# A change to a kernel

A Trainium2 kernel in raw Bass. Each change is traced through the code before it is run; then its result is given, and at the end why.

## The inputs

From the reference program:

~~~python
kernel_name = 'mk_gps_d1_gnn_r16_95bb1b'
~~~

The reference program's inputs, by name, type and shape:

~~~text
x: float32 [3125, 256]
src: int32 [100000]
dst: int32 [100000]
edge_attr_16: float32 [100000, 16]
L0_gnn_W_l: float32 [256, 256]
L0_gnn_b_l: float32 [256]
L0_gnn_W_r: float32 [256, 256]
L0_gnn_b_r: float32 [256]
L0_gnn_W_e: float32 [256, 16]
L0_gnn_att: float32 [4, 64]
L0_gnn_bias: float32 [256]
L0_mix_Wq: float32 [4, 256, 256]
L0_mix_Wk: float32 [4, 256, 256]
L0_mix_Wv: float32 [4, 256, 256]
L0_mix_Wo: float32 [4, 256, 256]
L0_mix_bo: float32 [4, 256]
L0_mix_ln1_g: float32 [4, 256]
L0_mix_ln1_b: float32 [4, 256]
L0_mix_W1: float32 [4, 256, 1024]
L0_mix_b1: float32 [4, 1024]
L0_mix_W2: float32 [4, 1024, 256]
L0_mix_b2: float32 [4, 256]
L0_mix_ln2_g: float32 [4, 256]
L0_mix_ln2_b: float32 [4, 256]
L0_ffn_Wr: float32 [256, 8]
L0_ffn_W1s: float32 [256, 1024]
L0_ffn_b1s: float32 [1024]
L0_ffn_W2s: float32 [1024, 256]
L0_ffn_b2s: float32 [256]
L0_ffn_W1p: float32 [8, 256, 1024]
L0_ffn_b1p: float32 [8, 1024]
L0_ffn_W2p: float32 [8, 1024, 256]
L0_ffn_b2p: float32 [8, 256]
~~~

## The kernel

This version passes the check below. Parts that the changes do not touch are left out, as marked.

~~~python
from contextlib import ExitStack
import numpy as np
import concourse.bass as bass
from concourse import mybir
F32 = mybir.dt.float32
I32 = mybir.dt.int32
U32 = mybir.dt.uint32
ALU = mybir.AluOpType
ACT = mybir.ActivationFunctionType
AX = mybir.AxisListType
N, D = 3125, 256
P = 125
NT = N // P
GT = 5
NG = NT // GT
GN = GT * P
KC = D // 128
# ... lines 18 to 22 left out
NTE = -(-E // TE)
# ... lines 24 to 26 left out
GH = 4
HD = D // GH
GW = HD + 2
GD = GH * GW
IG = 4
BSTEPS = 7
# ... lines 33 to 46 left out
WEIGH, SUM, ADD = 10, 11, 12
AHEAD = 3
SLOPE = 0.2
LOW = -float(2 ** 100)
MH, MD = 8, 32
FF = 1024
# ... lines 53 to 59 stand in the diff
        self._nc, self._all = nc, {}
    def __getitem__(self, name):
        if name not in self._all:
            self._all[name] = self._nc.alloc_semaphore(name=name)
# ... lines 64 to 72 left out
def layer_norm(v, s, tag, n, src, dst, st, mv, ve, rstd):
    v.sem_inc(s[tag + "_seen"], 1)
    for j in range(GT):
        v.bn_stats(st[:, j, :], src(j)).then_inc(s[tag + "_stats"], 1)
    v.wait_ge(s[tag + "_stats"], GT * n + GT)
    v.sem_inc(s[tag + "_seen"], 1)
    for j in range(GT):
        v.bn_aggr(mv[:, j, :], st[:, j, :]).then_inc(s[tag + "_aggr"], 1)
    v.wait_ge(s[tag + "_aggr"], GT * n + GT)
    v.tensor_scalar(ve[:, :], mv[:, :, 1], EPS, None, ALU.add).then_inc(s[tag + "_vareps"], 1)
    v.wait_ge(s[tag + "_rstd"], n + 1)
    for j in range(GT):
        v.tensor_scalar(dst(j), src(j), mv[:, j, 0:1], rstd[:, j:j + 1],
                        ALU.subtract, ALU.mult).then_inc(s[tag + "_out"], 1)
def rstd_side(p, s, tag, n, ve, rstd, mhalf):
    p.wait_ge(s[tag + "_vareps"], n + 1)
    p.tensor_tensor(rstd[:, :], ve[:, :], mhalf[:, :], ALU.pow).then_inc(s[tag + "_rstd"], 1)
def all_stats(v, s, tag, src, st, mv, ve, ready=None):
    for t in range(NT):
        if ready and t % GT == 0:
            ready(t // GT)
        v.bn_stats(st[:, t, :], src(t)).then_inc(s[tag + "_stats"], 1)
    v.wait_ge(s[tag + "_stats"], NT)
    for t in range(NT):
        v.bn_aggr(mv[:, t, :], st[:, t, :]).then_inc(s[tag + "_aggr"], 1)
    v.wait_ge(s[tag + "_aggr"], NT)
    v.tensor_scalar(ve[:, :], mv[:, :, 1], EPS, None, ALU.add).then_inc(s[tag + "_vareps"], 1)
    v.wait_ge(s[tag + "_rstd"], 1)
def normalised(v, s, tag, g, src, dst, mv, rstd):
    for t in range(g * GT, (g + 1) * GT):
        v.tensor_scalar(dst(t), src(t), mv[:, t, 0:1], rstd[:, t:t + 1], ALU.subtract, ALU.mult).then_inc(s[tag + "_out"], 1)
def row(x, g, j):
    return x[:, g * GT + j, :] if isinstance(g, int) else x[:, bass.ds(g * GT + j, 1), :].rearrange("p a d -> p (a d)")
def picked(a, l):
    if isinstance(l, int):
        return a[l]
    return a[bass.ds(l, 1)].rearrange("a b c -> (a b) c" if len(a.shape) == 3 else "a b -> (a b)")
def mixer(nc, s, XS, ident, w, xg_d, x, xn_d, sums_d, xx_d):
    with ExitStack() as c:
        def sb(name, shape, dt=F32):
            return c.enter_context(nc.sbuf_tensor(name, shape, dt))
# ... lines 114 to 126 stand in the diff
        w2 = sb("m_w2", [128, FC, D])
        ln1 = sb("m_ln1", [128, 2, KC])
        ln2 = sb("m_ln2", [128, 2, KC])
        b1 = sb("m_b1", [128, FC])
        bias = sb("m_bias", [P, 2, D])
        ones = sb("m_ones", [128, 128])
        st = sb("m_st", [P, GT, 6])
        mv = sb("m_mv", [P, GT, 2])
# ... lines 135 to 154 stand in the diff
        pH = ps("m_pH", [128, 4, 512])
        pO0 = ps("m_pO0", [128, 512])
# ... lines 157 to 170 stand in the diff
            def load_attn(l):
                for i, name in enumerate(("Wq", "Wk", "Wv")):
                    sp.dma_start(wqkv[:, :, i * D:(i + 1) * D], chunked(picked(w[name], l))).then_inc(s["m_attn_w"], 16)
                sp.dma_start(wo[:, :, :], chunked(picked(w["Wo"], l))).then_inc(s["m_attn_w"], 16)
                sp.dma_start(ln1[:, 0, :], picked(w["ln1_g"], l)).then_inc(s["m_attn_w"], 16)
                sp.dma_start(ln1[:, 1, :], picked(w["ln1_b"], l)).then_inc(s["m_attn_w"], 16)
# ... lines 177 to 186 left out
            with sp.Fori(0, DEPTH - 1) as l:
                sp.wait_ge(s["m_o_out"], PER_O * l + OUT_ATTN(NG - 2) + GT + 2)
                load_attn(l + 1)
                sp.wait_ge(s["m_o_out"], PER_O * l + PER_O + 2)
                load_ff(l + 1)
        @block.gpsimd
        def _(p):
            p.memset(mhalf[:, :], -0.5).then_inc(s["m_const"], 1)
            p.memset(ones[:, :], 1.0).then_inc(s["m_const"], 1)
# ... lines 196 to 202 stand in the diff
            def parts_of(g):
                rows = slice(g * GN, (g + 1) * GN) if isinstance(g, int) else bass.ds(g * GN, GN)
                for n, a in enumerate((x, xn_d, sums_d)):
                    p.dma_start(parts[:, n, :, :], a[rows, :].rearrange("(t p) d -> p t d", p=P)).then_inc(s["m_parts"], 16)
            def summed(g, n):
                p.wait_ge(s["m_parts"], 48 * n + 48)
                p.sem_inc(s["m_seen"], 1)
                p.tensor_tensor(parts[:, 0, :, :], parts[:, 0, :, :], parts[:, 1, :, :], ALU.add).then_inc(s["m_sum"], 1)
                p.wait_ge(s["m_sum"], 2 * n + 1)
                p.tensor_tensor(parts[:, 0, :, :], parts[:, 0, :, :], parts[:, 2, :, :], ALU.add).then_inc(s["m_sum"], 1)
                p.wait_ge(s["m_sum"], 2 * n + 2)
# ... lines 214 to 233 stand in the diff
        @block.tensor
        def _(pe):
            def cols(g, j):
                return slice((g * GT + j) * P, (g * GT + j + 1) * P) if isinstance(g, int) else bass.ds((g * GT + j) * P, P)
            def transposes(n, src, ready, count, outs):
                pe.wait_ge(s[ready], count)
                pe.wait_ge(s["m_t_out"], n + 1)
                pe.wait_ge(s["m_o_out"], outs + 2)
                for k in range(KC):
# ... lines 243 to 273 stand in the diff
                    o = pO[(j + parity) % 2][0:P, :]
                    if (j + parity) % 2:
                        pe.wait_ge(s["m_t_out"], t_out + 1)
                    pe.wait_ge(s["m_o_out"], PER_O * l + base + j + 1)
# ... lines 278 to 280 left out
            def attn_out(l, g, base, parity):
                t_out = PER_T * l + FILL_Q[4] + 1 if g < 2 else T2(l, g - 1) + 1
                out_rows(l, base, parity, lambda k, j: HT[:, k, cols(g, j)], MO, KC, t_out)
            def mlp_out(l, g, base, parity):
                pe.wait_ge(s["m_gelu"], FC * (NG * l + g) + FC + 2)
                out_rows(l, base, parity, lambda k, j: HID[:, k, j * P:(j + 1) * P], w2, FC,
                         T2(l, min(g + 1, NG - 1)) + 1)
            def hidden(l, g):
                pe.wait_ge(s["m_t_out"], T2(l, g) + 2)
                for f in range(FC):
                    b = 2 * (f % 2)
                    pe.wait_ge(s["m_gelu"], FC * (NG * l + g) + f + 1)
                    for h, (at, n) in enumerate(HALVES):
                        for k in range(KC):
                            ins = pe.matmul(pH[:, b + h, 0:n], w1[:, k, f * 128:(f + 1) * 128], H2[:, k, at:at + n],
                                            start=(k == 0), stop=(k == KC - 1))
                    ins.then_inc(s["m_hid"], 1)
            pe.wait_ge(s["m_const"], 3)
# ... lines 299 to 331 stand in the diff
                for m in range(KC):
                    pe.wait_ge(s["m_o_out"], PER_O * l + m + 1)
                    pe.matmul(pO[m], CT[:, m, :], wo[:, m, :], start=True, stop=True).then_inc(s["m_o_full"], 1)
# ... lines 335 to 365 stand in the diff
                    for f in range(FC):
                        b = 2 * (f % 2)
                        a.wait_ge(s["m_hid"], FC * (NG * l + g) + f + 1)
                        for h, (at, n) in enumerate(HALVES):
                            ins = a.activation(HID[:, f, at:at + n], pH[:, b + h, 0:n], ACT.Gelu, bias=b1[:, f:f + 1])
                        ins.then_inc(s["m_gelu"], 1)
        @block.vector
        def _(v):
            def norm(n, src, dst):
                layer_norm(v, s, "m_ln", n, src, dst, st, mv, ve, rstd)
            def out_transposed(n, dst, ln=None):
                v.wait_ge(s["m_t_full"], n + 1)
                for k in range(KC):
                    o = dst(k).rearrange("p (j q) -> p j q", j=GT)
                    i = pT[:, GT * k:GT * k + GT, 0:P]
                    if ln is None:
                        ins = v.tensor_copy(o, i)
                    else:
                        ins = v.tensor_scalar(o, i, ln[:, 0, k:k + 1], ln[:, 1, k:k + 1], ALU.mult, ALU.add)
# ... lines 385 to 417 stand in the diff
                v.wait_ge(s["m_biased"], 2 * NG * l + n + 1)
                v.sem_inc(s["m_bias_seen"], 1)
                for j in range(GT):
                    v.wait_ge(s["m_o_full"], PER_O * l + base + j + 1)
                    x = row(XS, g, j)
                    v.tensor_tensor(x, x, pO[(j + parity) % 2][0:P, :], ALU.add).then_inc(s["m_o_out"], 1)
# ... lines 424 to 479 stand in the diff
                    v.tensor_scalar(MO[:, m, :], pO[m], rk[:, m:m + 1], None, ALU.mult).then_inc(s["m_o_out"], 1)
# ... lines 481 to 496 stand in the diff
                with v.Fori(1, NG - 1) as g:
# ... lines 498 to 504 stand in the diff
    with ExitStack() as keep:
        def kept(name, shape, dt=F32):
            return keep.enter_context(nc.sbuf_tensor(name, shape, dt))
# ... lines 508 to 512 left out
        with ExitStack() as c:
# ... lines 514 to 520 left out
            st = c.enter_context(nc.sbuf_tensor("p_st", [P, NT, 6], F32))
            mv = c.enter_context(nc.sbuf_tensor("p_mv", [P, NT, 2], F32))
            ve = c.enter_context(nc.sbuf_tensor("p_ve", [P, NT], F32))
            rstd = c.enter_context(nc.sbuf_tensor("p_rstd", [P, NT], F32))
            mhalf = c.enter_context(nc.sbuf_tensor("p_mhalf", [P, NT], F32))
            pT = c.enter_context(nc.psum_tensor("p_pT", [128, 12, 128], F32))
            pP = c.enter_context(nc.psum_tensor("p_pP", [128, 2, 2, 512], F32))
            def sb(name, shape, dt=F32):
                return c.enter_context(nc.sbuf_tensor(name, shape, dt))
# ... lines 530 to 568 left out
            def _(sp):
                sp.dma_start(ends_i[:, 0, :], g["dstT"][0:1, 0:NTE].broadcast_to([NW, NTE])).then_inc(s["i_ends"], 16)
                sp.dma_start(ends_i[:, 1, :], g["dstT"][TE - 1:TE, 0:NTE].broadcast_to([NW, NTE])).then_inc(s["i_ends"], 16)
                for q in range(2):
                    sp.dma_start(XS[:, q * GT:(q + 1) * GT, :], x[q * GN:(q + 1) * GN, :].rearrange("(t p) d -> p t d", p=P)).then_inc(s[f"p_x{q}"], 16)
# ... lines 574 to 591 left out
                sp.dma_start(xn_d.rearrange("(t p) d -> p t d", p=P), XS[:, :, :]).then_inc(s["p_stored"], 16)
# ... lines 593 to 620 left out
            def _(a):
                for q in range(2, NG):
                    a.dma_start(XS[:, q * GT:(q + 1) * GT, :], x[q * GN:(q + 1) * GN, :].rearrange("(t p) d -> p t d", p=P)).then_inc(s[f"p_x{q}"], 16)
# ... lines 624 to 631 left out
            def _(p):
                p.memset(mhalf[:, :], -0.5).then_inc(s["p_const"], 1)
# ... lines 634 to 645 left out
                for k in range(CH):
                    at = bass.IndirectOffsetOnAxis(ap=tile_i[:, k:k + 1], axis=0)
                    p.indirect_dma_start(out=dst_i[:, k, :], out_offset=None, in_=g["dst"], in_offset=at).then_inc(s["i_dst"], 16)
                    p.indirect_dma_start(out=src_i[:, k, :], out_offset=None, in_=g["src"], in_offset=at).then_inc(s["i_src"], 16)
                    if k == 4:
                        rstd_side(p, s, "p_ln", 0, ve, rstd, mhalf)
                for k in range(CH):
                    at = bass.IndirectOffsetOnAxis(ap=tile_i[:, k:k + 1], axis=0)
# ... lines 654 to 658 left out
            def _(pe):
# ... lines 660 to 662 left out
                pe.matmul(pN[:, NW:2 * NW], wide[:, 0, :], ident[0:NW, 0:NW], start=True, stop=True)
                pe.matmul(pN[:, 2 * NW:3 * NW], wide[:, 1, :], ident[0:NW, 0:NW], start=True, stop=True).then_inc(s["i_tab"], 1)
                for q in range(NG):
# ... lines 666 to 668 left out
                    for k in range(KC):
                        for j in range(GT):
                            ins = pe.transpose(pT[:, GT * k + j, 0:P], XS[:, GT * q + j, k * 128:(k + 1) * 128], ident[0:P, 0:P])
# ... lines 672 to 675 left out
                for w in range(NW):
# ... lines 677 to 684 left out
                    if 0 <= n < 2 * CH:
# ... lines 686 to 689 left out
                        pe.transpose(pX[n % 2], t[:, n % CH, :], ident[:, :]).then_inc(s["i_x"], 1)
                pe.wait_ge(s["i_any"], 2)
                pe.transpose(pN[0:2 * CH, 0:128], anyb[:, :, :].rearrange("p n c -> p (n c)"), ident[:, :]).then_inc(s["i_any_turned"], 1)
            @block.vector
            def _(v):
# ... lines 695 to 705 left out
                then(v.tensor_reduce(counts[:, :], below[:, :, :], AX.X, ALU.add))
# ... lines 707 to 709 left out
                v.tensor_scalar(wide[:, 0, :], one28[:, :], nitems[:, 0:1], None, ALU.mult).then_inc(s["i_wide"], 1)
                v.tensor_scalar(wide[:, 1, :], one28[:, :], counts[:, 1:2], None, ALU.mult).then_inc(s["i_wide"], 1)
# ... lines 712 to 733 left out
                for t in range(NT):
                    if t % GT == 0:
                        v.wait_ge(s[f"p_x{t // GT}"], 16)
                    v.bn_stats(st[:, t, :], XS[:, t, :]).then_inc(s["p_ln_stats"], 1)
                v.wait_ge(s["p_ln_stats"], NT)
                for t in range(NT):
                    v.bn_aggr(mv[:, t, :], st[:, t, :]).then_inc(s["p_ln_aggr"], 1)
                v.wait_ge(s["p_ln_aggr"], NT)
                v.tensor_scalar(ve[:, :], mv[:, :, 1], EPS, None, ALU.add).then_inc(s["p_ln_vareps"], 1)
# ... lines 743 to 763 left out
                v.tensor_tensor(dl[:, :, :], dst_f[:, :, :], base[:, :].unsqueeze(2).broadcast_to([128, CH, TE]), ALU.subtract).then_inc(s["i_dl"], 1)
                v.wait_ge(s["p_linear"], 1)
                half = by_head(attx[:, :])
                beside = (ok[:, 1, :, :], dst_f[:, :, :])
                def between(w):
# ... lines 769 to 775 left out
                    elif w == 3:
                        v.wait_ge(s["i_inside"], 2)
                        v.tensor_tensor(ok[:, 0, :, :], ok[:, 0, :, :], ok[:, 1, :, :], ALU.mult).then_inc(s["i_inside"], 1)
                    elif w == 4:
                        v.wait_ge(s["i_inside"], 3)
                        v.wait_ge(s["i_next"], 1)
                        v.tensor_tensor(ok[:, 0, :, :], ok[:, 0, :, :], dst_f[:, :, :], ALU.mult).then_inc(s["i_key"], 1)
# ... lines 783 to 799 left out
                    elif FLAGS + 2 <= w < FLAGS + 4:
                        n = w - FLAGS - 2
                        v.wait_ge(s["i_unlike"], n + 1)
                        v.tensor_scalar(beside[n], beside[n], LOW, None, ALU.mult).then_inc(s["i_breaks"], 1)
# ... lines 804 to 819 left out
        with ExitStack() as mid:
            ACC = mid.enter_context(nc.sbuf_tensor("g_acc", [WN, NW, MW], F32))
            with ExitStack() as c:
                def sb(name, shape, dt=F32):
                    return c.enter_context(nc.sbuf_tensor(name, shape, dt))
# ... lines 825 to 842 left out
                OH = sb("b_oh", [TE, 2, IG, WN])
# ... lines 844 to 946 left out
                def _(pe):
                    def slot(i, base, t):
# ... lines 949 to 1009 left out
                        elif tau == 4:
                            pe.wait_ge(s["c_fade"], n)
                            row = OH[0:1, (t - SUM) % 2, 0, :]
# ... lines 1013 to 1018 left out
                def _(a):
                    def slot(i, base, t):
# ... lines 1021 to 1030 left out
                        if exists(base, t, -WEIGH):
                            ts = (t - WEIGH) % RING
                            of, m = PCX[:, ts // BSTEPS, :, :, :], M[:, t % 2, :, :]
                            first = IG * (ts % BSTEPS)
# ... lines 1035 to 1150 left out
            with ExitStack() as c:
                def sb(name, shape, dt=F32):
                    return c.enter_context(nc.sbuf_tensor(name, shape, dt))
# ... lines 1154 to 1159 left out
                S = sb("e_s", [WN, NW, D])
# ... lines 1161 to 1232 left out
                def _(v):
# ... lines 1234 to 1273 left out
                    for n in range(2):
                        at = slice(n * HALF, (n + 1) * HALF)
                        half = S[:, at, :]
                        hd = half.rearrange("p w (h d) -> p w h d", h=GH)
                        summed = ACC[:, at, 0:GD].rearrange("p w (h d) -> p w h d", h=GH)[:, :, :, 0:HD]
# ... lines 1279 to 1285 left out
BS = 256
# ... lines 1287 to 1290 left out
def experts(nc, s, XS, ident, w, out, xg_d, y_d, xx_d):
    with ExitStack() as c:
        def sb(name, shape, dt=F32):
            return c.enter_context(nc.sbuf_tensor(name, shape, dt))
        def ps(name, shape):
            return c.enter_context(nc.psum_tensor(name, shape, F32))
        HT = sb("f_ht", [128, KC, N])
# ... lines 1298 to 1303 left out
        HID = sb("f_hid", [128, 2, FC, BS])
# ... lines 1305 to 1310 left out
        ones = sb("f_ones", [P, P])
        st = sb("f_st", [P, NT, 6])
        mv = sb("f_mv", [P, NT, 2])
        ve = sb("f_ve", [P, NT])
        rstd = sb("f_rstd", [P, NT])
        mhalf = sb("f_mhalf", [P, NT])
# ... lines 1317 to 1335 left out
        before = sb("f_before", [P, BLOCKS, EXPERTS])
# ... lines 1337 to 1341 left out
        pH = ps("f_pH", [128, 4, 512])
# ... lines 1343 to 1359 left out
        def _(sp):
# ... lines 1361 to 1373 left out
            for g in range(NG):
                tiles, nodes = slice(g * GT, (g + 1) * GT), slice(g * GN, (g + 1) * GN)
# ... lines 1376 to 1554 left out
        def _(v):
# ... lines 1556 to 1563 left out
            def whole(g):
                tiles = XS[:, g * GT:(g + 1) * GT, :]
# ... lines 1566 to 1682 left out
def gps_layer(nc, a, out):
    with ExitStack() as c:
        zone = c.enter_context(nc.sbuf_tensor("XS", [128, NT * D], F32))
        XS = zone[0:P, :].rearrange("p (t d) -> p t d", d=D)
        ident = c.enter_context(nc.sbuf_tensor("ident", [128, 128], F32))
# ... lines 1688 to 1712 left out
def laid_out(inputs):
    a = {n: np.asarray(v) for n, v in inputs.items()}
    tiles = NTE + 1
# ... lines 1716 to 1745 left out
~~~

## The check

Each version is built for the chip and then run in the instruction-level simulator with its race detector on. The run must end, and the outputs must be finite and agree with the reference within bounds. A version can fail by a data race, a semaphore race, a deadlock, NaN or inf, wrong values, a read of memory that it has not written, or a refusal by the build. The simulator fills memory that was never written with NaN and refuses most reads of bytes that still belong to an earlier tile.

## Change 1, to the kernel above

~~~diff
--- before.py
+++ after.py
@@ -53,7 +53,6 @@
 FC = FF // 128
 QK_SCALE = float(MD) ** -0.25
 EPS = 1e-5
-LOWEST = -3.0e38
 CONSTS = 2
 class Names:
     def __init__(self, nc):
@@ -114,13 +113,13 @@
         def ps(name, shape):
             return c.enter_context(nc.psum_tensor(name, shape, F32))
         KK = sb("m_kk", [P, NT, D])
-        VV = sb("m_vv", [P, NT, D])
+        KE = sb("m_ke", [P, NT, D])
         HT = sb("m_ht", [128, KC, N])
         H2 = sb("m_h2", [128, KC, GN])
         N2 = sb("m_n2", [P, GT, D])
         HID = sb("m_hid", [128, FC, GN])
         QE = sb("m_qe", [P, 2, GT, D])
-        QN = sb("m_qn", [P, GT, D])
+        QH = HID[0:P, :, :].rearrange("p f n -> p (f n)")[:, 0:3 * GT * D].rearrange("p (g j d) -> p g j d", g=3, d=D)
         wqkv = sb("m_wqkv", [128, KC, 3 * D])
         wo = sb("m_wo", [128, KC, D])
         w1 = sb("m_w1", [128, KC, FF])
@@ -135,20 +134,23 @@
         ve = sb("m_ve", [P, GT])
         rstd = sb("m_rstd", [P, GT])
         mhalf = sb("m_mhalf", [P, NT])
-        st0 = sb("m_st0", [P, NT, 6])
-        mv0 = sb("m_mv0", [P, NT, 2])
-        ve0 = sb("m_ve0", [P, NT])
-        rstd0 = sb("m_rstd0", [P, NT])
+        st0 = sb("m_st0", [P, NG - 1, GT, 6])
+        mv0 = sb("m_mv0", [P, NG - 1, GT, 2])
+        ve0 = sb("m_ve0", [P, NG - 1, GT])
+        rstd0 = sb("m_rstd0", [P, NG - 1, GT])
         zero = sb("m_zero", [128, D])
         parts = sb("m_parts", [P, 3, GT, D])
-        qmax = sb("m_qmax", [P, GT, MH])
-        qsum = sb("m_qsum", [P, GT * MH])
-        qrec = sb("m_qrec", [P, GT * MH])
+        qmax = sb("m_qmax", [P, GT * MH])
+        qsum = sb("m_qsum", [P, NG, GT * MH])
+        qrec = sb("m_qrec", [P, NG, GT * MH])
         KM = sb("m_kmax", [P, D])
-        KG = sb("m_kgroup", [P, D])
+        KG = sb("m_kgroup", [P, 2, D])
         KS = sb("m_ksum", [P, GT, D])
+        KX = KS
         kcol = sb("m_kcol", [128, KC])
         kdiag = sb("m_kdiag", [128, KC, 128])
+        KH = sb("m_kh", [128, KC, D])
+        KB = sb("m_kb", [128, KC, D])
         CT = sb("m_ct", [128, KC, 128])
         rk = sb("m_rk", [128, KC])
         MO = sb("m_mo", [128, KC, D])
@@ -157,14 +159,21 @@
         pT = ps("m_pT", [128, 12, 128])
         pO = (pO0[:, 0:D], pT[:, 10:12, :].rearrange("p a b -> p (a b)"))
         block = c.enter_context(nc.Block())
+        def queries(g):
+            return QE[:, g, :, :] if g < 2 else QH[:, g - 2, :, :]
+        def by_heads(a):
+            return a.rearrange("p j (h d) -> p (j h) d", h=MH)
         PER_T, PER_O = 15, 52
-        FILL_Q = (4, 6, 7, 8, 9)
-        FILL_LN1 = (0, 1, 2, 3, 5)
+        FILL_LN1 = (0, 1, 2, 3, 4)
+        FILL_Q = (5, 6, 7, 8, 9)
+        LN1_DONE = (5, 15, 25, 35, 40)
+        TILES = 2 * NT
+        ROWS_OF = lambda u: (u + 2) % 4
         T2 = lambda l, g: PER_T * l + 10 + g
         OUT_FIRST, OUT_LAST = 2, 47
         OUT_ATTN = lambda g: 7 + 10 * g
         OUT_MLP = lambda g: 12 + 10 * g
-        KM_STEPS = NG + 1
+        KX_STEPS = NG + 2
         ATTN_DMAS, FF_DMAS = 7, 6
         @block.sync
         def _(sp):
@@ -196,7 +205,8 @@
             p.memset(CT[:, :, :], 0.0).then_inc(s["m_const"], 1)
             p.memset(zero[:, :], 0.0).then_inc(s["m_zero"], 1)
             p.wait_ge(s["m_const"], 3)
-            rstd_side(p, s, "m_ln0", 0, ve0, rstd0, mhalf)
+            for g in range(NG - 1):
+                rstd_side(p, s, "m_ln0", g, ve0[:, g, :], rstd0[:, g, :], mhalf[:, 0:GT])
             p.wait_ge(s["m_zero"], 1)
             p.dma_start(xg_d.rearrange("(c p) d -> p c d", p=128),
                         zero[:, :].unsqueeze(1).broadcast_to([128, xg_d.shape[0] // 128, D])).then_inc(s["m_zeroed"], 16)
@@ -214,20 +224,33 @@
                 p.sem_inc(s["m_seen"], 1)
                 rows = slice(g * GN, (g + 1) * GN) if isinstance(g, int) else bass.ds(g * GN, GN)
                 p.dma_start(xx_d[rows, :].rearrange("(t p) d -> p t d", p=P), parts[:, 0, :, :]).then_inc(s["m_xx"], 16)
-            parts_of(NG - 1)
-            summed(NG - 1, 0)
-            p.wait_ge(s["m_xx"], 16)
+            parts_of(0)
+            summed(0, 0)
             with p.Fori(0, DEPTH) as l:
+                rstd_side(p, s, "m_ln", 2 * NG * l, ve, rstd, mhalf[:, 0:GT])
                 p.wait_ge(s["m_xx"], 16 * l + 16)
                 p.sem_inc(s["m_seen"], 1)
-                parts_of(l)
-                summed(l, l + 1)
-                for g in range(1, NG):
+                parts_of(l + 1)
+                def q_norm(g):
+                    p.wait_ge(s["m_qrec"], NG * l + g + 1)
+                    q = by_heads(queries(g))
+                    p.tensor_tensor(q, q, qrec[:, g, :].unsqueeze(2).broadcast_to([P, GT * MH, MD]), ALU.mult).then_inc(s["m_qn"], 1)
+                def k_sum(g):
                     p.wait_ge(s["m_kexp"], NG * l + g + 1)
                     if g > 1:
                         p.wait_ge(s["m_ks"], (NG - 1) * l + g - 1)
-                    p.tensor_tensor(KS[:, :, :], KK[:, 0:GT, :] if g == 1 else KS[:, :, :], KK[:, g * GT:(g + 1) * GT, :], ALU.add).then_inc(s["m_ks"], 1)
-                with p.Fori(0, 2 * NG) as n:
+                    p.tensor_tensor(KS[:, :, :], KE[:, 0:GT, :] if g == 1 else KS[:, :, :], KE[:, g * GT:(g + 1) * GT, :], ALU.add).then_inc(s["m_ks"], 1)
+                q_norm(0)
+                k_sum(1)
+                q_norm(1)
+                k_sum(2)
+                summed(l + 1, l + 1)
+                q_norm(2)
+                k_sum(3)
+                q_norm(3)
+                k_sum(4)
+                q_norm(4)
+                with p.Fori(1, 2 * NG) as n:
                     rstd_side(p, s, "m_ln", 2 * NG * l + n, ve, rstd, mhalf[:, 0:GT])
             p.wait_ge(s["m_xx"], 16 * NG)
             p.wait_ge(s["m_zeroed"], 16)
@@ -243,31 +266,41 @@
                     for j in range(GT):
                         ins = pe.transpose(pT[:, GT * k + j, 0:P], src(j)[:, k * 128:(k + 1) * 128], ident[0:P, 0:P])
                 ins.then_inc(s["m_t_full"], 1)
-            def qkv(l, g, tiles):
+            def projected(l, n, g, tiles):
+                if n == 0:
+                    pe.wait_ge(s["m_t_out"], PER_T * l + FILL_LN1[g] + 2)
                 for j in tiles:
-                    t = NT * l + g * GT + j
-                    b = 2 * ((g * GT + j) % 2)
-                    pe.wait_ge(s["m_qkv_act"], t + (g == 0 and j == 0))
-                    pe.wait_ge(s["m_qkv_dve"], t + (g == 0 and j == 0))
+                    u = NT * n + g * GT + j
+                    if u >= 4:
+                        pe.wait_ge(s["m_kq_act"], TILES * l + u - 3)
                     for k in range(KC):
-                        pe.matmul(pH[0:P, b, 0:256], HT[:, k, cols(g, j)], wqkv[:, k, 0:256], start=(k == 0), stop=(k == KC - 1))
-                    for k in range(KC):
-                        ins = pe.matmul(pH[0:P, b + 1, 0:512], HT[:, k, cols(g, j)], wqkv[:, k, 256:768],
+                        ins = pe.matmul(pH[0:P, ROWS_OF(u), 0:D], HT[:, k, cols(g, j)], wqkv[:, k, (1 - n) * D:(2 - n) * D],
                                         start=(k == 0), stop=(k == KC - 1))
-                    ins.then_inc(s["m_qkv_full"], 1)
-            def context(l, g, first, last):
+                    ins.then_inc(s["m_kq_full"], 1)
+            def context(l, g, first, last, q_turned):
                 pe.wait_ge(s["m_kexp"], NG * l + g + 1)
                 for j in range(GT):
                     f, e = first and j == 0, last and j == GT - 1
-                    k_, v_ = row(KK, g, j), row(VV, g, j)
+                    n_, k_ = row(KK, g, j), row(KE, g, j)
+                    for m in range(KC):
+                        ins = pe.matmul(pH[:, m, 0:D], n_[:, m * 128:(m + 1) * 128], k_, start=f, stop=e)
+                if last:
+                    ins.then_inc(s["m_moment"], 1)
+                    pe.wait_ge(s["m_kq_act"], TILES * l + TILES)
+                    pe.wait_ge(s["m_ks"], (NG - 1) * l + NG - 1)
+                    for j in range(GT):
+                        ins = pe.matmul(pH[:, 2, 0:D], ones[0:P, :], KS[:, j, :], start=(j == 0), stop=(j == GT - 1))
+                    ins.then_inc(s["m_ksums"], 1)
+                    q_turned(NG - 1)
+                    for m in range(KC):
+                        for j in range(GT):
+                            pe.matmul(pO0[:, m:m + 1], KS[:, j, m * 128:(m + 1) * 128], ones[0:P, 0:1], start=(j == 0), stop=(j == GT - 1))
+                    pe.wait_ge(s["m_kh"], KC * l + KC)
                     for m in range(KC):
                         half = slice(m * 128, (m + 1) * 128)
-                        pe.matmul(pH[:, m, 0:128], v_[:, half], k_[:, half], start=f, stop=e)
-                if last:
-                    pe.wait_ge(s["m_ks"], (NG - 1) * l + NG - 1)
-                    for m in range(KC):
-                        for j in range(GT):
-                            ins = pe.matmul(pH[:, 2 + m, 0:1], KS[:, j, m * 128:(m + 1) * 128], ones[0:P, 0:1], start=(j == 0), stop=(j == GT - 1))
+                        for k in range(KC):
+                            ins = pe.matmul(pH[:, 3, half], wqkv[:, k, 512 + m * 128:512 + (m + 1) * 128], KH[:, k, half],
+                                            start=(k == 0), stop=(k == KC - 1))
                     ins.then_inc(s["m_ctx"], 1)
             def out_rows(l, base, parity, lhs, rhs, chunks, t_out):
                 for j in range(GT):
@@ -299,33 +332,52 @@
             with pe.Fori(0, DEPTH) as l:
                 pe.wait_ge(s["m_attn_w"], 16 * ATTN_DMAS * l + 16 * ATTN_DMAS)
                 def ln1_turned(g):
-                    transposes(PER_T * l + FILL_LN1[g], lambda j: row(KK, g, j), "m_ln_out", 50 * l + 25, PER_O * l)
+                    transposes(PER_T * l + FILL_LN1[g], lambda j: row(KK, g, j), "m_ln_out", 50 * l + LN1_DONE[g], PER_O * l)
                 def q_turned(g):
-                    transposes(PER_T * l + FILL_Q[g], lambda j: QN[:, j, :], "m_qn", NG * l + g + 1, PER_O * l)
+                    transposes(PER_T * l + FILL_Q[g], lambda j: queries(g)[:, j, :], "m_qn", NG * l + g + 1, PER_O * l)
+                def k_max_turned():
+                    pe.wait_ge(s["m_kmax"], l + 1)
+                    for k in range(KC):
+                        ins = pe.transpose(pO0[:, k * 128:k * 128 + P], KM[:, k * 128:(k + 1) * 128], ident[0:P, 0:P])
+                    ins.then_inc(s["m_kturned"], 1)
+                def k_max_rows():
+                    pe.wait_ge(s["m_kdiag"], KC * l + KC)
+                    for k in range(KC):
+                        ins = pe.matmul(pO0[0:P, 256 + k * 128:256 + (k + 1) * 128], ones[:, 0:P], kdiag[:, k, :], start=True, stop=True)
+                    ins.then_inc(s["m_kmax_rows"], 1)
                 ln1_turned(0)
                 ln1_turned(1)
-                for g in range(NG):
-                    qkv(l, g, (0, 1))
-                    if g + 2 < NG:
-                        ln1_turned(g + 2)
-                    qkv(l, g, (2, 3))
-                    if g:
-                        q_turned(g - 1)
-                    qkv(l, g, (4,))
-                pe.wait_ge(s["m_kmax"], KM_STEPS * l + NG + 1)
-                for k in range(KC):
-                    ins = pe.transpose(pO0[:, k * 128:k * 128 + P], KM[:, k * 128:(k + 1) * 128], ident[0:P, 0:P])
-                ins.then_inc(s["m_kturned"], 1)
-                pe.wait_ge(s["m_kdiag"], KC * l + KC)
-                for k in range(KC):
-                    ins = pe.matmul(pO0[0:P, 256 + k * 128:256 + (k + 1) * 128], ones[:, 0:P], kdiag[:, k, :], start=True, stop=True)
-                ins.then_inc(s["m_kmax_rows"], 1)
-                pe.wait_ge(s["m_qkv_act"], NT * l + NT + 1)
-                pe.wait_ge(s["m_qkv_dve"], NT * l + NT + 1)
-                for g in range(NG):
-                    if g == NG - 1:
-                        q_turned(4)
-                    context(l, g, g == 0, g == NG - 1)
+                projected(l, 0, 0, (0, 1))
+                ln1_turned(2)
+                projected(l, 0, 0, (2, 3, 4))
+                projected(l, 0, 1, (0, 1))
+                ln1_turned(3)
+                projected(l, 0, 1, (2, 3, 4))
+                projected(l, 0, 2, (0, 1))
+                ln1_turned(4)
+                projected(l, 0, 2, (2, 3, 4))
+                projected(l, 0, 3, range(GT))
+                projected(l, 0, 4, range(GT))
+                projected(l, 1, 0, (0, 1, 2, 3))
+                k_max_turned()
+                projected(l, 1, 0, (4,))
+                projected(l, 1, 1, (0,))
+                k_max_rows()
+                projected(l, 1, 1, (1, 2, 3, 4))
+                projected(l, 1, 2, range(GT))
+                projected(l, 1, 3, (0, 1, 2))
+                q_turned(0)
+                projected(l, 1, 3, (3, 4))
+                projected(l, 1, 4, range(GT))
+                q_turned(1)
+                pe.wait_ge(s["m_kq_act"], TILES * l + TILES - 2)
+                context(l, 0, True, False, q_turned)
+                context(l, 1, False, False, q_turned)
+                q_turned(2)
+                context(l, 2, False, False, q_turned)
+                context(l, 3, False, False, q_turned)
+                q_turned(3)
+                context(l, 4, False, True, q_turned)
                 pe.wait_ge(s["m_ct"], 8 * l + 8)
                 pe.wait_ge(s["m_t_out"], PER_T * l + FILL_Q[4] + 2)
                 pe.wait_ge(s["m_ksub"], NG * l + NG)
@@ -335,31 +387,54 @@
                 pe.wait_ge(s["m_o_out"], PER_O * l + 4)
                 attn_out(l, 0, OUT_FIRST, 0)
                 attn_out(l, 1, OUT_ATTN(0), 1)
-                transposes(T2(l, 0), lambda j: N2[:, j, :], "m_ln_out", 50 * l + 30, PER_O * l + OUT_ATTN(0) + GT)
+                transposes(T2(l, 0), lambda j: N2[:, j, :], "m_ln_out", 50 * l + 45, PER_O * l + OUT_ATTN(0) + GT)
                 pe.wait_ge(s["m_ff_w"], 16 * FF_DMAS * l + 16 * FF_DMAS)
                 for g in range(NG - 1):
                     if g:
                         attn_out(l, g + 1, OUT_ATTN(g), 1)
                     hidden(l, g)
-                    transposes(T2(l, g + 1), lambda j: N2[:, j, :], "m_ln_out", 50 * l + 10 * g + 35, PER_O * l + OUT_ATTN(g) + GT)
+                    transposes(T2(l, g + 1), lambda j: N2[:, j, :], "m_ln_out", 50 * l + 10 * g + 50, PER_O * l + OUT_ATTN(g) + GT)
                     mlp_out(l, g, OUT_MLP(g), 0)
                 hidden(l, NG - 1)
                 mlp_out(l, NG - 1, OUT_LAST, 1)
         @block.scalar
         def _(a):
             with a.Fori(0, DEPTH) as l:
+                def rows_out(n, g, tiles):
+                    for j in tiles:
+                        u = NT * n + g * GT + j
+                        a.wait_ge(s["m_kq_full"], TILES * l + u + 1)
+                        a.activation(queries(g)[:, j, :] if n else row(KE, g, j), pH[0:P, ROWS_OF(u), 0:D], ACT.Copy).then_inc(s["m_kq_act"], 1)
+                def q_exp(g):
+                    a.wait_ge(s["m_qless"], NG * l + g + 1)
+                    a.activation(queries(g), queries(g), ACT.Exp, scale=QK_SCALE).then_inc(s["m_qexp"], 1)
+                def k_exp(g):
+                    a.wait_ge(s["m_ksub"], NG * l + g + 1)
+                    kg = KE[:, g * GT:(g + 1) * GT, :]
+                    a.activation(kg, kg, ACT.Exp, scale=QK_SCALE).then_inc(s["m_kexp"], 1)
                 for g in range(NG):
-                    for j in range(GT):
-                        b = 2 * ((g * GT + j) % 2)
-                        a.wait_ge(s["m_qkv_full"], NT * l + g * GT + j + 1)
-                        a.activation(row(KK, g, j), pH[0:P, b + 1, 0:256], ACT.Copy)
-                        a.activation(row(VV, g, j), pH[0:P, b + 1, 256:512], ACT.Copy).then_inc(s["m_qkv_act"], 1)
-                    a.wait_ge(s["m_qkv_dve"], NT * l + g * GT + GT + 1)
-                    a.activation(QE[:, g % 2, :, :], QE[:, g % 2, :, :], ACT.Exp, scale=QK_SCALE).then_inc(s["m_qexp"], 1)
-                with a.Fori(0, NG) as g:
-                    a.wait_ge(s["m_ksub"], NG * l + g + 1)
-                    kg = KK[:, bass.ds(g * GT, GT), :]
-                    a.activation(kg, kg, ACT.Exp, scale=QK_SCALE).then_inc(s["m_kexp"], 1)
+                    rows_out(0, g, range(GT))
+                rows_out(1, 0, range(GT))
+                rows_out(1, 1, (0, 1, 2, 3))
+                q_exp(0)
+                rows_out(1, 1, (4,))
+                k_exp(0)
+                rows_out(1, 2, (0, 1))
+                k_exp(1)
+                rows_out(1, 2, (2, 3))
+                q_exp(1)
+                rows_out(1, 2, (4,))
+                rows_out(1, 3, (0, 1, 2))
+                k_exp(2)
+                rows_out(1, 3, (3,))
+                q_exp(2)
+                rows_out(1, 3, (4,))
+                rows_out(1, 4, (0, 1, 2))
+                k_exp(3)
+                rows_out(1, 4, (3, 4))
+                q_exp(3)
+                k_exp(4)
+                q_exp(4)
                 a.wait_ge(s["m_ff_w"], 16 * FF_DMAS * l + 16 * FF_DMAS)
                 with a.Fori(0, NG) as g:
                     a.wait_ge(s["m_o_full"], PER_O * l + 10 * g + 7)
@@ -385,33 +460,37 @@
                 ins.then_inc(s["m_t_out"], 1)
             def group_cols(g):
                 return lambda k: HT[:, k, g * GN:(g + 1) * GN] if isinstance(g, int) else HT[:, k, bass.ds(g * GN, GN)]
-            def q_tile(l, g, j):
-                t = NT * l + g * GT + j
-                b = 2 * ((g * GT + j) % 2)
-                v.wait_ge(s["m_qkv_full"], t + 1)
-                q = pH[0:P, b, 0:256].rearrange("p (h d) -> p h d", h=MH)
-                v.tensor_reduce(qmax[:, j, :], q, AX.X, ALU.max).then_inc(s["m_qmax"], 1)
-                v.wait_ge(s["m_qmax"], t + 1)
-                v.tensor_tensor(QE[:, g % 2, j, :].rearrange("p (h d) -> p h d", h=MH), q,
-                                qmax[:, j, :].unsqueeze(2).broadcast_to([P, MH, MD]), ALU.subtract).then_inc(s["m_qkv_dve"], 1)
+            def q_less(l, g):
+                v.wait_ge(s["m_kq_act"], TILES * l + NT + g * GT + GT)
+                v.tensor_reduce(qmax[:, :], by_heads(queries(g)), AX.X, ALU.max).then_inc(s["m_qmax"], 1)
+                v.wait_ge(s["m_qmax"], NG * l + g + 1)
+                v.tensor_tensor(by_heads(queries(g)), by_heads(queries(g)), qmax[:, :].unsqueeze(2).broadcast_to([P, GT * MH, MD]),
+                                ALU.subtract).then_inc(s["m_qless"], 1)
             def k_max(l, g):
-                v.wait_ge(s["m_qkv_act"], NT * l + g * GT + GT + 1)
-                kg = KK[:, g * GT:(g + 1) * GT, :] if isinstance(g, int) else KK[:, bass.ds(g * GT, GT), :]
-                v.tensor_reduce(KG[:, :], kg.rearrange("p j d -> p d j"), AX.X, ALU.max).then_inc(s["m_kgroup"], 1)
-                v.wait_ge(s["m_kgroup"], NG * l + g + 1)
-                v.wait_ge(s["m_kmax"], KM_STEPS * l + g + 1)
-                v.tensor_tensor(KM[:, :], KM[:, :], KG[:, :], ALU.max).then_inc(s["m_kmax"], 1)
-            def q_exp(g):
-                return QE[:, g % 2, :, :].rearrange("p j (h d) -> p (j h) d", h=MH)
+                v.wait_ge(s["m_kq_act"], TILES * l + g * GT + GT)
+                if g > 1:
+                    v.wait_ge(s["m_kx"], KX_STEPS * l + g - 1)
+                v.tensor_tensor(KX[:, :, :], KE[:, 0:GT, :] if g == 1 else KX[:, :, :], KE[:, g * GT:(g + 1) * GT, :], ALU.max).then_inc(s["m_kx"], 1)
+            def k_max_folded(l, n):
+                v.wait_ge(s["m_kx"], KX_STEPS * l + NG - 2 + n)
+                a, b = ((KX[:, 0:2, :], KX[:, 2:4, :]), (KX[:, 0, :], KX[:, 1, :]), (KX[:, 0, :], KX[:, 4, :]))[n]
+                v.tensor_tensor(a, a, b, ALU.max).then_inc(s["m_kx"], 1)
+            def k_max_last(l):
+                v.wait_ge(s["m_kq_act"], TILES * l + NT)
+                last = KE[:, (NG - 1) * GT:, :]
+                v.tensor_tensor(KG[:, :, :], last[:, 0:2, :], last[:, 2:4, :], ALU.max).then_inc(s["m_kgroup"], 1)
+                v.wait_ge(s["m_kx"], KX_STEPS * l + NG + 1)
+                v.tensor_tensor(KX[:, 0, :], KX[:, 0, :], last[:, 4, :], ALU.max).then_inc(s["m_kx"], 1)
+                v.wait_ge(s["m_kgroup"], 2 * l + 1)
+                v.tensor_tensor(KG[:, 0, :], KG[:, 0, :], KG[:, 1, :], ALU.max).then_inc(s["m_kgroup"], 1)
+                v.wait_ge(s["m_kgroup"], 2 * l + 2)
+                v.wait_ge(s["m_kx"], KX_STEPS * l + KX_STEPS)
+                v.tensor_tensor(KM[:, :], KX[:, 0, :], KG[:, 0, :], ALU.max).then_inc(s["m_kmax"], 1)
             def q_sum(l, g):
                 v.wait_ge(s["m_qexp"], NG * l + g + 1)
-                v.tensor_reduce(qsum[:, :], q_exp(g), AX.X, ALU.add).then_inc(s["m_qsum"], 1)
+                v.tensor_reduce(qsum[:, g, :], by_heads(queries(g)), AX.X, ALU.add).then_inc(s["m_qsum"], 1)
                 v.wait_ge(s["m_qsum"], NG * l + g + 1)
-                v.reciprocal(qrec[:, :], qsum[:, :]).then_inc(s["m_qrec"], 1)
-            def q_norm(l, g):
-                v.wait_ge(s["m_qrec"], NG * l + g + 1)
-                v.tensor_tensor(QN[:, :, :].rearrange("p j (h d) -> p (j h) d", h=MH), q_exp(g),
-                                qrec[:, :].unsqueeze(2).broadcast_to([P, GT * MH, MD]), ALU.mult).then_inc(s["m_qn"], 1)
+                v.reciprocal(qrec[:, g, :], qsum[:, g, :]).then_inc(s["m_qrec"], 1)
             def add_rows(l, g, base, parity, which, n):
                 x = XS[:, g * GT:(g + 1) * GT, :] if isinstance(g, int) else XS[:, bass.ds(g * GT, GT), :]
                 v.tensor_tensor(x, x, bias[:, which, :].unsqueeze(1).broadcast_to([P, GT, D]), ALU.add).then_inc(s["m_biased"], 1)
@@ -424,56 +503,93 @@
             def norm_after(l, g, n, base, dst):
                 v.wait_ge(s["m_o_out"], PER_O * l + base + GT + 2)
                 norm(n, lambda j: row(XS, g, j), dst)
-            for name, k in (("m_t_out", 1), ("m_o_out", 2), ("m_gelu", 2), ("m_qkv_act", 1), ("m_qkv_dve", 1)):
+            for name, k in (("m_t_out", 1), ("m_o_out", 2), ("m_gelu", 2)):
                 v.sem_inc(s[name], k)
-            all_stats(v, s, "m_ln0", lambda t: XS[:, t, :], st0, mv0, ve0)
-            for g in range(NG):
-                normalised(v, s, "m_ln0", g, lambda t: XS[:, t, :], lambda t: KK[:, t, :], mv0, rstd0)
-            v.wait_ge(s["m_ln0_out"], NT)
-            v.sem_inc(s["m_ln_out"], NT)
+            def first_stats(g):
+                for j in range(GT):
+                    v.bn_stats(st0[:, g, j, :], XS[:, g * GT + j, :]).then_inc(s["m_ln0_stats"], 1)
+                v.wait_ge(s["m_ln0_stats"], GT * g + GT)
+                for j in range(GT):
+                    v.bn_aggr(mv0[:, g, j, :], st0[:, g, j, :]).then_inc(s["m_ln0_aggr"], 1)
+                v.wait_ge(s["m_ln0_aggr"], GT * g + GT)
+                v.tensor_scalar(ve0[:, g, :], mv0[:, g, :, 1], EPS, None, ALU.add).then_inc(s["m_ln0_vareps"], 1)
+            def first_norm(g):
+                v.wait_ge(s["m_ln0_rstd"], g + 1)
+                if g:
+                    v.sem_inc(s["m_ln_out"], GT)
+                for j in range(GT):
+                    v.tensor_scalar(row(KK, g, j), XS[:, g * GT + j, :], mv0[:, g, j, 0:1], rstd0[:, g, j:j + 1],
+                                    ALU.subtract, ALU.mult).then_inc(s["m_ln_out"], 1)
+            first_stats(0)
+            for g in range(1, NG - 1):
+                first_stats(g)
+                first_norm(g - 1)
+            first_norm(NG - 2)
             with v.Fori(0, DEPTH) as l:
                 v.wait_ge(s["m_attn_w"], 16 * ATTN_DMAS * l + 16 * ATTN_DMAS)
-                v.memset(KM[:, :], LOWEST).then_inc(s["m_kmax"], 1)
-                out_transposed(PER_T * l + FILL_LN1[0], group_cols(0), ln1)
-                out_transposed(PER_T * l + FILL_LN1[1], group_cols(1), ln1)
-                for g in range(NG):
-                    q_tile(l, g, 0)
-                    if g:
-                        k_max(l, g - 1)
-                    q_tile(l, g, 1)
-                    if g:
-                        q_sum(l, g - 1)
-                    if g + 2 < NG:
-                        out_transposed(PER_T * l + FILL_LN1[g + 2], group_cols(g + 2), ln1)
-                    q_tile(l, g, 2)
-                    if g:
-                        q_norm(l, g - 1)
-                    q_tile(l, g, 3)
-                    if g:
-                        out_transposed(PER_T * l + FILL_Q[g - 1], group_cols(g - 1))
-                    q_tile(l, g, 4)
-                k_max(l, 4)
+                def ln1_out(g):
+                    out_transposed(PER_T * l + FILL_LN1[g], group_cols(g), ln1)
+                def q_out(g):
+                    out_transposed(PER_T * l + FILL_Q[g], group_cols(g))
+                def k_less(g):
+                    if g == 0:
+                        v.wait_ge(s["m_kmax_rows"], l + 1)
+                        v.sem_inc(s["m_k_seen"], 1)
+                    kg = KE[:, g * GT:(g + 1) * GT, :]
+                    v.tensor_tensor(kg, kg, pO0[0:P, 256:512].unsqueeze(1).broadcast_to([P, GT, D]), ALU.subtract).then_inc(s["m_ksub"], 1)
+                ln1_out(0)
+                ln1_out(1)
+                v.wait_ge(s["m_o_out"], PER_O * l + 2)
+                norm(2 * NG * l, lambda j: row(XS, NG - 1, j), lambda j: row(KK, NG - 1, j))
+                ln1_out(2)
+                ln1_out(3)
+                k_max(l, 1)
+                ln1_out(4)
+                k_max(l, 2)
+                k_max(l, 3)
+                for n in range(3):
+                    k_max_folded(l, n)
+                k_max_last(l)
                 v.wait_ge(s["m_kturned"], l + 1)
                 v.tensor_reduce(kcol[:, :], pO0[:, 0:D].rearrange("p (k n) -> p k n", k=KC)[:, :, 0:P], AX.X, ALU.max).then_inc(s["m_kcol"], 1)
                 v.wait_ge(s["m_kcol"], l + 1)
                 for k in range(KC):
                     v.tensor_scalar(kdiag[:, k, :], ident[:, :], kcol[:, k:k + 1], None, ALU.mult).then_inc(s["m_kdiag"], 1)
-                v.wait_ge(s["m_kmax_rows"], l + 1)
-                v.wait_ge(s["m_qkv_act"], NT * l + NT + 1)
+                q_less(l, 0)
+                k_less(0)
+                k_less(1)
+                q_less(l, 1)
+                q_sum(l, 0)
+                k_less(2)
+                q_less(l, 2)
+                q_sum(l, 1)
+                k_less(3)
+                q_out(0)
+                q_less(l, 3)
+                q_sum(l, 2)
+                k_less(4)
+                q_out(1)
+                q_less(l, 4)
+                q_sum(l, 3)
+                q_out(2)
+                q_sum(l, 4)
+                q_out(3)
+                q_out(4)
+                v.wait_ge(s["m_ksums"], l + 1)
+                for k in range(KC):
+                    v.tensor_scalar(KB[:, k, :], pH[:, 2, 0:D], ln1[:, 1, k:k + 1], None, ALU.mult).then_inc(s["m_kb"], 1)
+                v.wait_ge(s["m_moment"], l + 1)
+                v.wait_ge(s["m_kb"], KC * l + KC)
                 v.sem_inc(s["m_k_seen"], 1)
-                kmax_rows = pO0[0:P, 256:512].unsqueeze(1).broadcast_to([P, GT, D])
-                with v.Fori(0, NG) as g:
-                    kg = KK[:, bass.ds(g * GT, GT), :]
-                    v.tensor_tensor(kg, kg, kmax_rows, ALU.subtract).then_inc(s["m_ksub"], 1)
-                q_sum(l, 4)
-                q_norm(l, 4)
-                out_transposed(PER_T * l + FILL_Q[4], group_cols(4))
+                for k in range(KC):
+                    v.scalar_tensor_tensor(out=KH[:, k, :], in0=pH[:, k, 0:D], scalar=ln1[:, 0, k:k + 1], in1=KB[:, k, :],
+                                           op0=ALU.mult, op1=ALU.add).then_inc(s["m_kh"], 1)
                 v.wait_ge(s["m_ctx"], l + 1)
-                v.reciprocal(rk[:, :], pH[:, 2:4, 0]).then_inc(s["m_rk"], 1)
+                v.reciprocal(rk[:, :], pO0[:, 0:KC]).then_inc(s["m_rk"], 1)
                 for m in range(KC):
                     for b in range(4):
                         r = slice(32 * b, 32 * b + 32)
-                        v.tensor_copy(CT[r, m, 32 * b:32 * b + 32], pH[r, m, 32 * b:32 * b + 32]).then_inc(s["m_ct"], 1)
+                        v.tensor_copy(CT[r, m, 32 * b:32 * b + 32], pH[r, 3, m * 128 + 32 * b:m * 128 + 32 * b + 32]).then_inc(s["m_ct"], 1)
                 v.wait_ge(s["m_rk"], l + 1)
                 for m in range(KC):
                     v.wait_ge(s["m_o_full"], PER_O * l + m + 1)
@@ -481,16 +597,16 @@
                 v.wait_ge(s["m_ff_w"], 16 * FF_DMAS * l + 16 * FF_DMAS)
                 to_n2, to_h2 = (lambda j: N2[:, j, :]), (lambda k: H2[:, k, :])
                 add_rows(l, 0, OUT_FIRST, 0, 0, 0)
-                norm_after(l, 0, 10 * l, OUT_FIRST, to_n2)
+                norm_after(l, 0, 10 * l + 1, OUT_FIRST, to_n2)
                 add_rows(l, 1, OUT_ATTN(0), 1, 0, 1)
                 out_transposed(T2(l, 0), to_h2, ln2)
                 def ln1_after(g):
-                    norm_after(l, g, 10 * l + 2 * g + 2, OUT_MLP(g), lambda j: row(KK, g, j))
+                    norm_after(l, g, 10 * l + 2 * g + 3, OUT_MLP(g), lambda j: row(KK, g, j))
                 def ff_group(g, first):
                     if not first:
                         add_rows(l, g + 1, OUT_ATTN(g), 1, 0, 2 * g + 1)
                         ln1_after(g - 1)
-                    norm_after(l, g + 1, 10 * l + 2 * g + 1, OUT_ATTN(g), to_n2)
+                    norm_after(l, g + 1, 10 * l + 2 * g + 2, OUT_ATTN(g), to_n2)
                     out_transposed(T2(l, g + 1), to_h2, ln2)
                     add_rows(l, g, OUT_MLP(g), 0, 1, 2 * g + 2)
                 ff_group(0, True)
@@ -498,7 +614,6 @@
                     ff_group(g, False)
                 ln1_after(NG - 2)
                 add_rows(l, NG - 1, OUT_LAST, 1, 1, 2 * NG - 1)
-                norm_after(l, NG - 1, 10 * l + 9, OUT_LAST, lambda j: row(KK, NG - 1, j))
 def graph_attention(nc, s, zone, XS, ident, x, xn_d, g, sums_d, scratch):
     key_d, dl_d, eat_d, ea_d, xl_d, wl_d, breaks_d, any_d = (scratch[n] for n in ("key", "dl", "eat", "ea", "xl", "wl", "breaks", "any"))
     by_head = lambda a: a.rearrange("p (h d) -> p h d", h=GH)
~~~

### Trace

1. The diff in order.
- `LOWEST` goes. `VV` becomes `KE`; `QN` goes; `QH` is a view of `HID`'s first 3*5*256 = 3840 columns.
- `st0`..`rstd0` get a group axis of 4. `qsum`, `qrec` get NG. `KG` is [P,2,D], `KX = KS`. `KH`, `KB` are new.
- Constants: FILL tables, `LN1_DONE`, `TILES` = 50, `ROWS_OF`, `KX_STEPS` = 7.
- Pool: rstd per group, `parts_of(0)` first, `q_norm` moves to Pool.
- PE: `projected`, a new `context` (banks 0, 1 moment; bank 2 key sums; bank 3 context; `pO0[:, 0:2]`).
- Activation: `rows_out`, `q_exp`, `k_exp` interleaved.
- Vector: `q_less`, `k_max` tree, `KB`/`KH`, layer-norm counts.

2. Algebra. K = LN1·Wk; KE = exp(K - max). The context is V^T KE with V = n·diag(g)·Wv + b·Wv, where n is the row in `KK`. Moment pH[:, m] = n[:, m half]^T KE, summed over tiles. `KH` = g*moment + b*colsum(KE). Then pH[:, 3, half m] = sum over k of Wv[k, m half]^T KH[k, half], which is V^T KE, v on partitions, k on columns. `pH[:, 2]` comes from `ones[0:P, :]`, giving the column sum in all 128 rows. Correct.

3. Space. `HID` has FC*GN = 8*625 = 5000 columns, and 3840 fits. Added: `KH`, `KB` 2 KiB each, `KG` 1 KiB, `qsum`/`qrec` 4*160*2 = 1280 bytes; removed: `QN` 5120 bytes, and stats shrink. Net growth is about 2 KiB or less.

4. ROWS_OF: u = 0 gives bank 2, then 3, 0, 1. PE waits `m_kq_act >= TILES*l + u - 3` for u >= 4, so tile u-4 has been copied. For u < 4 at l > 0, pH was used by `hidden` and by the last context (bank 3 read by `CT` copies). `hidden(NG-1)` banks are read by Gelu, and `mlp_out` waits for m_gelu = 8*(5l+4)+10, all Gelus. At l = 0 the banks are fresh. Activation's order: rows_out visits u = 0..49 monotonically: 1,0; 1,1 (0-3),(4); 1,2 (0,1),(2,3),(4); 1,3 (0,1,2),(3),(4); 1,4 (0-2),(3,4). Complete.

5. Before `context(0)`: PE waits `m_kq_act >= 50l + 48`, so u = 0..47 are copied. u = 48 has ROWS_OF 50%4 = 2, u = 49 gives 3. Banks 0, 1 held u = 46, 47, both copied. Bank 2 waits for 50. The moment group spans banks 0, 1 with one accumulation per bank. Closed.

6. Can Activation reach count 48 without PE context? `rows_out(1,4,(0,1,2))` follows `k_exp(2)`, `q_exp(2)`, which need `k_less(2)`, `q_less(2)`. q_less(l,2) waits 50l+25+15 = 40: u up to 39, group 2's last is u = 25+14 = 39, copied before `k_exp(2)`. `q_exp(2)` follows (1,3,(3,)). Vector: q_less 2, q_sum(1) (q_exp(1) was issued earlier), k_less(3), q_out(0). q_out(0) needs PE's q_turned(0), after projected(1,3,(0,1,2)), i.e. u = 40..42, needing act count 39. It needs m_qn 1: Pool q_norm(0) after m_qrec 1. Then q_less(3) waits 45: u = 44 copied, Activation after q_exp(2), and PE reaches projected(1,3,(3,4)) after q_turned(0), whose m_t_out need is examined next. k_less(4), q_out(1): PE q_turned(1) follows projected(1,4), u = 49 needs act 46, i.e. u = 45 copied: Activation (1,4,(0,1,2)) precedes `k_exp(3)`. Closed. q_less(4) needs 50: Activation k_exp(3) needs k_less(3) done. Good. q_sum(3) waits q_exp(3), after (3,4). q_out(2): PE q_turned(2) comes after context(0), context(1), needing kexp 1, 2. m_qn 3: Pool's q_norm(2).

7. Pool order: q_norm(0), k_sum(1), q_norm(1), k_sum(2), summed(l+1), q_norm(2).. k_sum(1) waits kexp 2, issued before q_exp(1). The waits run ahead only. `summed(l+1)` waits `m_parts` 48(l+2): parts_of(0) before the loop, parts_of(l+1) in trip l; fine for l = 0..4 only if rows exist. DEPTH's line is omitted. Final wait `m_xx >= 16 * NG`, and the old loop ran parts_of(l) with one before it: NG-1, then 0..DEPTH-1, so DEPTH = 4 for 5 groups. New: 0, then 1..4. Closed. `summed`'s m_sum is 2n+2 with n = l+1.

8. Pool's first rstd: `rstd_side(2*NG*l)` waits `m_ln_vareps >= 10l+1`. Vector norm(10l) before ln1_out(2). Inner loop n = 1..9. Norm numbers: 0; 1; ff_group(0): g+1 at 2; ff_group(g): ln1_after(g-1) at 2(g-1)+3 = 2g+1, then 2g+2; last group g = 3: 7, 8; ln1_after(3) = 9. Sequence 0,1,2,3,4,...,9 is in order. Pool's vareps order matches.

9. `m_ln_out` counts. Prologue: first_norm(0) adds 5, then g = 1..3 add 5 by sem_inc and 5 each: 5, 15, 25, 35. norm(0) adds 5: 40. LN1_DONE = (5,15,25,35,40). For later layers: norm n=1 brings 45, n=2 50, n=3 (ln1 group 0) 55 = 50+5, n=4 60, n=5 65 = 50+15, n=7 75, n=9 85 = 50+35. Matches. N2 waits: 50l+45; g: 50l+10g+50: n = 2g+2 gives 45+5(2g+1) = 50+10g. Matches. The sem_inc(GT) executed before the previous group's tensor_scalars complete could let a wait be met by a mix: the 15 total requires all ten writes plus 5. But PE waiting 5 for group 0 while Vector's sem_inc(5) at g = 1 occurs: first_norm(1) follows `first_stats(2)`, whose completions `m_ln0_stats`, `m_ln0_aggr` are waited for.10. The last pair needs care: `first_norm(2)` and `first_norm(3)` are adjacent, so `sem_inc(GT)` can bring the count to 25 while group 2's five writes are in flight; the Trainium skill (PSUM page) warns that a sequencer instruction does not wait for completion. Can PE's wait for 25 pass early? PE reaches `ln1_turned(2)` only after `projected(l, 0, 0, (0, 1))`, which waits `m_t_out >= 2`, raised by `ln1_out(0)` on Vector behind all four norms. The Trainium skill calls the Vector queue strict FIFO, so all 35 are in by then. Wait 15 is live earlier, but the increment toward group 2 follows `first_stats(2)` and `first_stats(3)`, whose waits on later completions cover group 1. Wait 5 precedes any extra increment. No early value reaches a reader.

11. KX steps: k_max 1..3 give 1, 2, 3; folds wait 3, 4, 5 and give 4, 5, 6; `k_max_last` waits 6, gives 7, then waits 7. Tiles: groups 0-3 folded per j, then j 0,1 with 2,3, then 0 with 1, then 4; group 4 likewise. All 25 tiles are covered. `KX = KS`: Pool's first write waits m_kexp 2, after Vector's `k_less`, after the last read of KX. Next layer's KX write follows Vector's wait on `m_ctx`, after PE's last KS read.

12. `QH` in `HID`: rows_out(1,2) follows PE's m_kq_full, behind the previous layer's `mlp_out` reads. The next Gelu waits `m_hid`, behind q_turned(4). HT group g is overwritten by q_out(g) only after q_turned(g), issued after projected(1, g).

13. `pO0`: k_max_turned writes after m_kmax; rows after kdiag; columns 0:2 after kexp of group 4, hence after every k_less read. PE's `pO[0]` write waits `m_ct`, and the reciprocal reading `pO0[:, 0:KC]` precedes those copies in Vector's queue. Accumulations sharing bank 3 and pO0 run one after another, so the bit clear of the second start harms no open sum.

14. Operands: `scalar_tensor_tensor` has one PSUM input and SBUF `KB`; Pool touches only SBUF in q_norm; `KH` and `KB` are written before use. `ln1` and `wqkv` reload waits for attention outputs of group 4, after bank 3 is formed.

15. Weighing: no count, bank or alias fails. The riskiest new access is PE's read of `KK` group 2 behind the bare `sem_inc(GT)`; `projected`'s wait on `m_t_out` closes it. The residual doubt is how strictly the detector judges that increment. The forecast is a pass.

Verdict before the run: it passes the check (chance of passing: 73 in 100).

### Result

The version passed the check. It also gave the right result on a Trainium2 chip.

## Why change 1 passed

A near version failed with a data race:

~~~text
RaceCondition: Single-core race (core 0)
READ(m_ht) without proper synchronization with prior op WRITE(m_ht) which is DVE instruction #2226, but this READ is only synchronized with DVE instructions through #2224.
Prior Instruction I-7918 : DVE TensorScalarPtr wait:S[m_t_full]>=R[DVE_tmp_7915] out=[dt.float32@m_ht_set+2500:[[6250, 128], [1, 625]]] in=[dt.float32@m_pT_set:[[1536, 128], [128, 5], [1, 125]], dt.float32@m_ln1_set:[[4, 128], [1, 1]], dt.float32@m_ln1_set+2:[[4, 128], [1, 1]]] op0=AluOpType.mult reverse0=False op1=AluOpType.add reverse1=False apply_transpose=False is_tensor_scalar_addr=False is_scalar_tensor_tensor=False is_tensor_tensor_scan=False negate_second_output=False 
[cut]
~~~

From that version to this one (the hunks that bear on the fault; 6 others are left out):

~~~diff
--- before.py
+++ after.py
@@ -269,4 +268,6 @@
                 ins.then_inc(s["m_t_full"], 1)
             def projected(l, n, g, tiles):
+                if n == 0:
+                    pe.wait_ge(s["m_t_out"], PER_T * l + FILL_LN1[g] + 2)
                 for j in tiles:
                     u = NT * n + g * GT + j
~~~

The easiest break is PE reading `HT` before Vector has filled it. `transposes` waits only `m_t_out >= n + 1`, so each call vouches for the fills before it, not its own. `ln1_turned(1)` to `ln1_turned(4)` wait 2, 3, 4 and 5 at l = 0, which cover the `HT` columns of groups 0 to 3 before their projections. Group 4 has no later transpose before `projected(l, 0, 4, range(GT))`. The `m_kq_act` waits up to that projection count Activation copies and do not order Vector's `ln1_out(4)`.

The new line `pe.wait_ge(s["m_t_out"], PER_T * l + FILL_LN1[g] + 2)` asks for 6 for group 4, reached only by `ln1_out(4)`.

The near version lacks that line. Its message names a Vector write at `m_ht_set+2500`, that is 4 * 625, so k = 0 of group 4, with scalars from `m_ln1_set`: `ln1_out(4)`. The reader is likely the matmul of `projected(l, 0, 4, ...)` (the message cuts it off). The deciding rule is the message's: a read must be synchronised with the last write. The code supplies the counts. On a chip the matmul could take old `HT` columns; not run.

The trace in hindsight. The forecast was right. Step 10 quoted the decisive wait but used it to settle the `m_ln_out` count. No step asked who orders the `HT` fill of group 4 before its projection, the place where the near version broke, so the main risk was closed only in passing. One step has a false phrase: step 10, "Wait 5 precedes any extra increment". Nothing orders PE's wait before the `sem_inc`; it is safe because `first_norm(1)` comes after `first_stats(2)`, whose waits cover group 0's five writes. Step 6 left a promised `m_t_out` check undone: `q_turned(0)` needs 6, met by `ln1_out(4)`. Step 7 rested on an unprinted DEPTH. The pass settles the doubt about the detector and the bare `sem_inc(GT)`.

To carry over. When a pipeline of transposes and fills is reordered, check for the last group which wait covers its own fill before the matmul reads it, since a wait made for the next transpose covers only the earlier groups.
